# A change to a kernel

A Trainium2 kernel in raw Bass. Each change is traced through the code before it is run; then its result is given, and at the end why.

## The inputs

From the reference program:

~~~python
kernel_name = 'mk_prb_d1_jaxref_r4_b81d77'
~~~

The reference program's inputs, by name, type and shape:

~~~text
L0_attn_tokens: float32 [16, 512, 256]
L0_attn_Wqg: float32 [256, 1280]
L0_attn_Wkv: float32 [256, 1280]
L0_attn_Wout: float32 [1024, 256]
L0_ffn_router_weight: float32 [16, 256]
L0_ffn_e_bias: float32 [16]
L0_ffn_gate_w: float32 [16, 128, 256]
L0_ffn_up_w: float32 [16, 128, 256]
L0_ffn_down_w: float32 [16, 256, 128]
L0_ffn_sh_gate_w: float32 [256, 256]
L0_ffn_sh_up_w: float32 [256, 256]
L0_ffn_sh_down_w: float32 [256, 256]
~~~

## The kernel

This version passes the check below. Parts that the changes do not touch are left out, as marked.

~~~python
from contextlib import ExitStack
import concourse.bass as bass
from concourse import mybir
F32 = mybir.dt.float32
F16 = mybir.dt.float16
I32 = mybir.dt.int32
ALU = mybir.AluOpType
ACT = mybir.ActivationFunctionType
AX = mybir.AxisListType
P = 128
B, T, D = 16, 512, 256
H, DK, DV = 16, 16, 64
E, NG, GE = 16, 4, 4
ES = 2
EA = E + ES
NB = T // P
KD = D // P
NP_ = H // 2
QK_W = 2 * H * DK
V_AT = QK_W
G_AT = V_AT + H * DV
WA_W = G_AT + H * DV
# ... lines 23 to 26 left out
P_SCALE = 2.0 ** 14
V_SCALE = 2.0 ** 8
C_SCALE = 2.0 ** 8
AG_UNSCALE = 1.0 / (P_SCALE * V_SCALE)
# ... lines 31 to 34 left out
STEPS = NP_ * NB
ORDER = list(range(E, EA)) + list(range(E))
ROUTED = [e for e in ORDER if e < E]
# ... lines 38 to 50 left out
def plan_steps():
# ... lines 52 to 54 left out
    for s in range(STEPS):
# ... lines 56 to 60 left out
        steps.append(mine)
    steps[-1] += items[at:]
    return steps
# ... lines 64 to 79 stand in the diff
    seq += [("AV", STEPS - 1), ("G", 0)] + TAIL[:1] + [("N", NP_ - 1), ("G", 1)] + TAIL[1:3]
    seq += [("G", 2), ("WT", 0)] + TAIL[3:] + [("WB", 0), ("WB", 1)]
    for t in range(NP_):
        if t + 3 < NP_:
# ... lines 84 to 100 stand in the diff
HEAD_STEPS = 1 + RSQRT_STEPS + 4
def build_layer(nc, x, x_t, wa, w_gate, w_up, w_down, w_out, w_router, bias, ident, ident_h, sel, tri, out_t):
    with ExitStack() as ctx:
        def sb(name, shape, dt=F32):
            return ctx.enter_context(nc.sbuf_tensor(name, shape, dt))
        def sem(name):
            return ctx.enter_context(nc.semaphore(name))
        wa_h, wa_l = sb("wa_h", [P, KD, WA_W], F16), sb("wa_l", [P, KD, WA_W], F16)
# ... lines 109 to 112 left out
        wr = sb("wr", [P, KD, E])
        bias_sb = sb("bias_sb", [P, E])
        id32, id16 = sb("id32", [P, P]), sb("id16", [P, P], F16)
        sel16 = sb("sel16", [2 * H, H * DV], F16)
        pair_sel = sb("pair_sel", [P, 2])
        tri_sb = sb("tri_sb", [P, NG * NG])
        eps_qkv = sb("eps_qkv", [P, 1])
        inv_a, inv_m = sb("inv_a", [P, 1]), sb("inv_m", [P, 1])
# ... lines 121 to 127 left out
        x_sb = sb("x_sb", [P, NB, D])
        y_sb = sb("y_sb", [P, KD, T])
        xf = sb("xf", [P, KD, T])
        xh, xl = sb("xh", [P, KD, T], F16), sb("xl", [P, KD, T], F16)
        NR_, NH_ = 4, 4
        ring = sb("ring", [P, NR_, T])
        qk_raw = ring[:, :, :]
        ph, pl = sb("ph", [P, NH_, T], F16), sb("pl", [P, NH_, T], F16)
        wide = sb("wide", [P, NP_, T])
        v_raw = wide[:, :, :].rearrange("p (k a) t -> p k (a t)", k=NB)
        agg = wide
        qst, kst = sb("qst", [P, 2, 2 * T], F16), sb("kst", [P, 2, 2 * T], F16)
        qt, kt = sb("qt", [P, NP_, T], F16), sb("kt", [P, NP_, T], F16)
        vh, vl = sb("vh", [P, NB, H * DV], F16), sb("vl", [P, NB, H * DV], F16)
        sq = sb("sq", [P, 2, T])
        sg = sb("sg", [P, 2, T])
        gate_sb = sb("gate_sb", [P, 3, T])
        hf = sb("hf", [P, 2, T])
        hh, hl = sb("hh", [P, 2, T], F16), sb("hl", [P, 2, T], F16)
        ah, al = sb("ah", [P, 2, T], F16), sb("al", [P, 2, T], F16)
        ct, wt = sb("ct", [2 * E, T], F16), sb("wt", [2 * H, T], F16)
        cst, wst = sb("cst", [P, NB, 2 * E], F16), sb("wst", [P, NB, 2 * H], F16)
# ... lines 150 to 156 left out
        sc_s, sc_b, sc_m = (sb(f"sc_{c}", [P, NB, E]) for c in "sbm")
# ... lines 158 to 165 left out
        av = ctx.enter_context(nc.psum_tensor("av", [P, T], F32))
        acc = [ctx.enter_context(nc.psum_tensor(f"acc{n}", [P, T], F32)) for n in range(KD)]
        wk = [ctx.enter_context(nc.psum_tensor(f"wk{n}", [P, T], F32)) for n in range(NW)]
        x_loaded, res_loaded, stored = sem("x_loaded"), sem("res_loaded"), sem("stored")
        work_full = sem("work_full")
        sim_full, relu_done, square_done = sem("sim_full"), sem("relu_done"), sem("square_done")
        ph_done, pl_done, av_step = sem("ph_done"), sem("pl_done"), sem("av_step")
        agg_done, agg_sq_done = sem("agg_done"), sem("agg_sq_done")
        down_done, y_done = sem("down_done"), sem("y_done")
        ln_step, xn_done, xf_done = sem("ln_step"), sem("xn_done"), sem("xf_done")
        xh_done, xl_done = sem("xh_done"), sem("xl_done")
        raw_done, rawsq_done, norm_done = sem("raw_done"), sem("rawsq_done"), sem("norm_done")
# ... lines 178 to 180 left out
        v_hi, v_lo = sem("v_hi"), sem("v_lo")
        score_done, route_step, ct_done = sem("score_done"), sem("route_step"), sem("ct_done")
        silu_done, sgc_done = sem("silu_done"), sem("sgc_done")
        hf_done, h_hi, h_lo = sem("hf_done"), sem("h_hi"), sem("h_lo")
        n_done, th_done, wt_done = sem("n_done"), sem("th_done"), sem("wt_done")
        gsilu_done, gate_done, gw_done = sem("gsilu_done"), sem("gate_done"), sem("gw_done")
        a_done, a_hi, a_lo = sem("a_done"), sem("a_hi"), sem("a_lo")
        out_mm = sem("out_mm")
# ... lines 189 to 201 stand in the diff
                "R": (score_done, 1, 1),
                "QK": (raw_done, 3 * NB, n + 1),
                "V": (raw_done, 3 * NB, NB + n + 1),
# ... lines 205 to 210 left out
                "G": (gsilu_done, NP_, n + 1),
                "WT": (wt_done, 1, 1),
                "WB": (gw_done, NP_, n + 1),
                "X": (xf_done, NB, n + 1),
# ... lines 215 to 227 stand in the diff
                body(b, False)
            body(B - 1, True)
        block = ctx.enter_context(nc.Block())
        @block.sync
        def _(sp):
            def load_x(b):
                sp.wait_ge(work_full, filled(b - 1, ("X", NB - 1)))
                sp.dma_start(x_sb[:, :, :], x[b].rearrange("(k p) d -> p k d", p=P)).then_inc(x_loaded, 16)
            load_x(0)
            def body(b, last):
# ... lines 238 to 241 left out
                sp.wait_ge(y_done, upto(b, KD, KD))
                sp.dma_start(out_t[b].rearrange("(m p) t -> p m t", p=P), y_sb[:, :, :]).then_inc(stored, 16)
            rounds(sp, body)
            sp.wait_ge(stored, 16 * B)
        @block.vector
        def _(dve):
            v = nc.vector
            class Chain:
                def __init__(self, s, b, per):
                    self.s, self.b, self.per, self.n = s, b, per, 0
                def __call__(self, ins):
                    ins.then_inc(self.s, 1)
                    self.n += 1
                    dve.wait_ge(self.s, self.b * self.per + self.n)
                def end(self):
                    assert self.n == self.per, (self.n, self.per)
# ... lines 258 to 288 left out
            def tokens_lo(b):
                dve.wait_ge(xf_done, upto(b, NB, NB))
                dve.wait_ge(xh_done, upto(b, 1, 1))
                dve.wait_ge(work_full, filled(b - 1, ("G", NP_ - 1)))
                v.tensor_tensor(xl[:, :, :], xf[:, :, :], xh[:, :, :], ALU.subtract).then_inc(xl_done, 1)
            def sums(b, n):
                dve.wait_ge(rawsq_done, upto(b, 3 * NB, n + 1))
                if n < NB:
                    v.tensor_reduce(qn_a[:, n, :], sq[:, n % 2, :].rearrange("p (h d) -> p h d", d=DK), AX.X,
                                    ALU.add).then_inc(norm_done, 1)
                else:
                    k, half = (n - NB) // 2, (n - NB) % 2
                    v.tensor_reduce(vn_a[:, k, half * 8:half * 8 + 8],
                                    sq[:, n % 2, :].rearrange("p (h d) -> p h d", d=DV), AX.X,
                                    ALU.add).then_inc(norm_done, 1)
            def norms_begin(b, which):
                if which == "qk":
                    dve.wait_ge(qkn_done, upto(b, NB, 0))
                    dve.wait_ge(norm_done, upto(b, 3 * NB, NB))
                    link, a, y = Chain(qn_step, b, 1 + RSQRT_STEPS), qn_a, qn_y
                else:
                    dve.wait_ge(vn_done, upto(b, 2 * NB, 0))
                    dve.wait_ge(norm_done, upto(b, 3 * NB, 3 * NB))
# ... lines 312 to 315 left out
            def norms_round(link, which):
                a, y, t = (qn_a, qn_y, qn_t) if which == "qk" else (vn_a, vn_y, vn_t)
                newton(link, a[:, :, :], y[:, :, :], t[:, :, :])
            def unit_qk(b, k):
                dve.wait_ge(raw_done, upto(b, 3 * NB, k + 1))
                blk = qk_raw[:, k, :].rearrange("p (h d) -> p h d", d=DK)
                v.scalar_tensor_tensor(out=blk, in0=blk, scalar=QK_SCALE,
                                       in1=qn_y[:, k, :].unsqueeze(2).to_broadcast([P, 2 * H, DK]),
                                       op0=ALU.mult, op1=ALU.mult).then_inc(qkn_done, 1)
            def unit_v(b, n):
                k, half = n // 2, n % 2
                dve.wait_ge(raw_done, upto(b, 3 * NB, NB + n + 1))
                blk = v_raw[:, k, half * T:half * T + T].rearrange("p (h d) -> p h d", d=DV)
                v.scalar_tensor_tensor(out=blk, in0=blk, scalar=V_SCALE,
                                       in1=vn_y[:, k, half * 8:half * 8 + 8].unsqueeze(2).to_broadcast([P, 8, DV]),
                                       op0=ALU.mult, op1=ALU.mult).then_inc(vn_done, 1)
            def turned(b, n):
                k, c = n // 4, n % 4
# ... lines 334 to 340 stand in the diff
                dve.wait_ge(score_done, upto(b, 1, 1))
                link(tt(sc_b[:, :, :], sc_s[:, :, :], bias_sb[:, :].unsqueeze(1).to_broadcast([P, NB, E]), ALU.add))
                two = sc_b[:, :, :].rearrange("p k (g a c) -> p (k g) a c", a=2, c=2)
                link(tt(pmax[:, :, :], two[:, :, :, 0], two[:, :, :, 1], ALU.max))
                link(tt(pmin[:, :, :], two[:, :, :, 0], two[:, :, :, 1], ALU.min))
                link(tt(g_a[:, :], pmax[:, :, 0], pmax[:, :, 1], ALU.max))
                link(tt(g_b[:, :], pmax[:, :, 0], pmax[:, :, 1], ALU.min))
                link(tt(g_c[:, :], pmin[:, :, 0], pmin[:, :, 1], ALU.max))
                link(tt(g_b[:, :], g_b[:, :], g_c[:, :], ALU.max))
                link(tt(g_s[:, :], g_a[:, :], g_b[:, :], ALU.add))
            def route_masks(b, link):
# ... lines 352 to 364 left out
            def route_top(b, link):
# ... lines 366 to 375 left out
                for n, d in enumerate((1, 2, 4, 8)):
                    src, dst = pre[n % 2], pre[(n + 1) % 2]
# ... lines 378 to 383 left out
            def route_weights(b, link):
                link(tt(sc_s[:, :, :], sc_s[:, :, :], more[:, :, :], ALU.mult))
                link(v.tensor_reduce(cnt[:, :], sc_s[:, :, :], AX.X, ALU.add))
                link(v.tensor_scalar(cnt[:, :], cnt[:, :], EPS_TW, None, ALU.add))
                link(v.reciprocal(cnt[:, :], cnt[:, :]))
                link(v.scalar_tensor_tensor(out=sc_m[:, :, :], in0=sc_s[:, :, :], scalar=ROUTE_SCALE * C_SCALE,
                                            in1=cnt[:, :].unsqueeze(2).to_broadcast([P, NB, E]),
                                            op0=ALU.mult, op1=ALU.mult))
                dve.wait_ge(work_full, filled(b - 1, ("CT", 0)))
                link(v.tensor_copy(cst[:, :, 0:E], sc_m[:, :, :]))
                link(tt(cst[:, :, E:2 * E], sc_m[:, :, :], cst[:, :, 0:E], ALU.subtract))
            def probs(b, n):
                dve.wait_ge(square_done, upto(b, 2 * STEPS, n + 1))
                dve.wait_ge(av_step, upto(b, STEPS, n // 2 - 1))
                v.tensor_copy(ph[:, n % NH_, :], ring[:, n % NR_, :]).then_inc(ph_done, 1)
            def probs_lo(b, n):
                dve.wait_ge(ph_done, upto(b, 2 * STEPS, n + 1))
                v.tensor_tensor(pl[:, n % NH_, :], ring[:, n % NR_, :], ph[:, n % NH_, :],
                                ALU.subtract).then_inc(pl_done, 1)
            def weigh(b, e):
# ... lines 404 to 410 stand in the diff
                dve.wait_ge(silu_done, upto(b, EA, n + 1))
                if e < E:
                    dve.wait_ge(sgc_done, upto(b, E, ROUTED.index(e) + 1))
# ... lines 414 to 427 stand in the diff
                dve.wait_ge(n_done, upto(b, NP_, NP_))
                link(v.tensor_scalar(an_a[:, :, :], an_a[:, :, :], EPS_L2 ** 2, None, ALU.max))
                rsqrt(link, an_a[:, :, :], an_y[:, :, :], an_t[:, :, :])
                link(v.tensor_tensor(an_t[:, :, :], an_a[:, :, :], an_y[:, :, :], ALU.mult))
# ... lines 432 to 434 left out
                link(v.tensor_copy(wst[:, :, 0:H], an_a[:, :, :]))
                link(v.tensor_tensor(wst[:, :, H:2 * H], an_a[:, :, :], wst[:, :, 0:H], ALU.subtract))
                link.end()
# ... lines 438 to 444 stand in the diff
                dve.wait_ge(agg_done, upto(b, NP_, t + 1))
                v.scalar_tensor_tensor(out=agg[:, t, :], in0=agg[:, t, :], scalar=attn_scale[:, 0:1],
                                       in1=gate_sb[:, t % 3, :], op0=ALU.mult, op1=ALU.mult).then_inc(a_done, 1)
            def finish(b):
                dve.wait_ge(out_mm, upto(b, NP_, NP_))
                dve.wait_ge(res_loaded, upto(b, 16, 16))
# ... lines 451 to 471 stand in the diff
                sums(b, 5)
                norms_round(link_qk, "qk")
                norms_round(link_qk, "qk")
                link_qk.end()
# ... lines 476 to 503 stand in the diff
                    for n in (2 * s, 2 * s + 1):
# ... lines 505 to 511 stand in the diff
                head_norms(b, NP_ - 1)
                head_scales(b)
# ... lines 514 to 521 stand in the diff
        def _(act):
            a = nc.scalar.activation
            def turn_tokens(b, k):
                act.wait_ge(work_full, filled(b, ("X", k)))
                act.wait_ge(work_full, filled(b - 1, ("R", 0)))
# ... lines 527 to 562 stand in the diff
                    act.wait_ge(work_full, filled(b, ("T", 4 * k - 5)))
                else:
                    act.wait_ge(work_full, filled(b - 1, ("T", 4 * k + 11)))
                blk = qk_raw[:, k, :]
                for c, dst, dims in ((0, qst, 0), (1, kst, 1)):
                    src = blk[:, c * H * DK:(c + 1) * H * DK].rearrange("p (h d) -> p h d", d=DK)
                    src = src.unsqueeze(2).to_broadcast([P, H, 2, DK])
                    to = dst[:, k % 2, :].rearrange("p (h a c d) -> p h a c d", a=2, c=2, d=DK)
                    to = to[:, :, 0, :, :] if c == 0 else to[:, :, :, 0, :]
                    a(to, src, ACT.Copy).then_inc(qk_hi, 1)
            def split_hi_v(b, n):
                k, half = n // 2, n % 2
                act.wait_ge(vn_done, upto(b, 2 * NB, n + 1))
                act.wait_ge(av_step, upto(b, STEPS, 0))
                a(vh[:, k, half * T:half * T + T], v_raw[:, k, half * T:half * T + T], ACT.Copy).then_inc(v_hi, 1)
            def relu(b, n):
                act.wait_ge(sim_full, upto(b, 2 * STEPS, n + 1))
                act.wait_ge(pl_done, upto(b, 2 * STEPS, n - NR_ + 1))
                if n < NR_:
                    act.wait_ge(qk_lo, upto(b, 2 * NB, 2 * NB))
                a(ring[:, n % NR_, :], sim[n % 2][:, :], ACT.Relu, scale=S_SCALE).then_inc(relu_done, 1)
            def square(b, n):
                act.wait_ge(relu_done, upto(b, 2 * STEPS, n + 1))
                a(ring[:, n % NR_, :], ring[:, n % NR_, :], ACT.Square).then_inc(square_done, 1)
            def silu(b, e):
# ... lines 588 to 613 stand in the diff
            def expert_item(b, kind, e):
                if kind == "g":
                    silu(b, e)
# ... lines 617 to 647 stand in the diff
                gate(b, 1)
                act.wait_ge(an_step, upto(b, HEAD_STEPS, HEAD_STEPS - 3))
                nc.scalar.activation(th[:, :, :], an_t[:, :, :], ACT.Tanh).then_inc(th_done, 1)
                for kind, e in TAIL[1:3]:
                    expert_item(b, kind, e)
# ... lines 653 to 659 stand in the diff
                    act.wait_ge(a_done, upto(b, NP_, t + 1))
                    act.wait_ge(out_mm, upto(b, NP_, t - 1))
# ... lines 662 to 670 stand in the diff
            tt = nc.gpsimd.tensor_tensor
            def split_lo_qk(b, k):
                for c, dst in ((0, qst), (1, kst)):
                    pool.wait_ge(qk_hi, upto(b, 2 * NB, 2 * k + c + 1))
                    src = qk_raw[:, k, c * H * DK:(c + 1) * H * DK].rearrange("p (h d) -> p h d", d=DK)
                    src = src.unsqueeze(2).to_broadcast([P, H, 2, DK])
                    to = dst[:, k % 2, :].rearrange("p (h a c d) -> p h a c d", a=2, c=2, d=DK)
# ... lines 678 to 702 stand in the diff
                    pool.wait_ge(a_hi, upto(b, NP_, t + 1))
                    pool.wait_ge(out_mm, upto(b, NP_, t - 1))
                    tt(al[:, t % 2, :], agg[:, t, :], ah[:, t % 2, :], ALU.subtract).then_inc(a_lo, 1)
            rounds(pool, body)
        @block.tensor
        def _(pe):
            mm, turn = nc.tensor.matmul, nc.tensor.transpose
            def products(dst, w_parts, x_parts, first=True, last=True):
                (w_h, w_l), (x_h, x_l) = w_parts, x_parts
                terms = [(w, x_h) for w in (w_h, w_l)] + [(w_h, x_l)]
                n = len(terms) * len(w_h)
                i = 0
                for w, xx in terms:
                    for k in range(len(w_h)):
                        ins = mm(dst, w[k], xx[k], start=first and i == 0, stop=last and i == n - 1)
                        i += 1
                return ins
            def turn_tokens(b, k):
# ... lines 721 to 734 stand in the diff
                pe.wait_ge(xh_done, upto(b, 1, 1))
# ... lines 736 to 742 stand in the diff
            def turn_qk(b, n):
                k, c = n // 4, n % 4
                pe.wait_ge(qk_lo, upto(b, 2 * NB, 2 * k + (1 if c < 2 else 2)))
# ... lines 746 to 757 stand in the diff
                if s == 0:
                    pe.wait_ge(qk_turned, upto(b, 4 * NB, 4 * NB))
                for half in range(2):
                    n = 2 * s + half
                    pe.wait_ge(relu_done, upto(b, 2 * STEPS, n - 1))
# ... lines 763 to 765 left out
            def values(b, s):
                pair, j = s // NB, s % NB
                pe.wait_ge(pl_done, upto(b, 2 * STEPS, 2 * s + 2))
                if pair == 0:
                    pe.wait_ge(v_lo, upto(b, 2 * NB, 2 * (j + 1)))
                if j == 0:
                    pe.wait_ge(agg_done, upto(b, NP_, pair))
# ... lines 773 to 778 left out
                ins.then_inc(av_step, 1)
            def head_sums(b, t):
# ... lines 781 to 787 stand in the diff
                n = ORDER.index(e)
                cols = slice(e * P, (e + 1) * P)
                if kind == "c":
# ... lines 791 to 803 stand in the diff
                else:
                    pe.wait_ge(h_hi, upto(b, EA, n + 1))
                    pe.wait_ge(h_lo, upto(b, EA, n + 1))
                    if n == 0:
                        pe.wait_ge(y_done, upto(b, KD, 0))
                    for m in range(KD):
                        mc = slice(m * P, (m + 1) * P)
                        ins = products(acc[m][:, :], ([down_h[:, e, mc]], [down_l[:, e, mc]]),
                                       ([hh[:, n % 2, :]], [hl[:, n % 2, :]]), first=(n == 0), last=False)
                    ins.then_inc(down_done, 1)
# ... lines 814 to 826 stand in the diff
                for m in range(KD):
                    mc = slice(m * P, (m + 1) * P)
# ... lines 829 to 849 stand in the diff
                        values(b, n)
                    elif kind == "N":
# ... lines 852 to 856 left out
                    elif kind == "WT":
                        pe.wait_ge(an_step, upto(b, HEAD_STEPS, HEAD_STEPS))
                        turn_small(b, ("WT", 0), wst)
                    elif kind == "WB":
                        spread(b, n)
# ... lines 862 to 868 stand in the diff
                  attn_scale, out_scale):
    with ExitStack() as ctx:
        def sb(name, shape, dt=F32):
            return ctx.enter_context(nc.sbuf_tensor(name, shape, dt))
        def sem(name):
            return ctx.enter_context(nc.semaphore(name))
        raw = {"wa": sb("raw_wa", [P, KD * WA_W]), "gate": sb("raw_gate", [P, KD * EA * P]),
# ... lines 876 to 886 left out
        power, scale = sb("power", [P, 3]), sb("scale", [P, 3])
# ... lines 888 to 899 left out
        def _(sp):
# ... lines 901 to 904 left out
        def _(act):
# ... lines 906 to 1016 left out
~~~

## The check

Each version is built for the chip and then run in the instruction-level simulator with its race detector on. The run must end, and the outputs must be finite and agree with the reference within bounds. A version can fail by a data race, a semaphore race, a deadlock, NaN or inf, wrong values, a read of memory that it has not written, or a refusal by the build. The simulator fills memory that was never written with NaN and refuses most reads of bytes that still belong to an earlier tile.

## Change 1, to the kernel above

~~~diff
--- before.py
+++ after.py
@@ -64,16 +64,17 @@
 HEAD = ITEMS[:HEAD_ITEMS]
 PLAN = plan_steps()
 TAIL = ITEMS[len(ITEMS) - TAIL_ITEMS:]
+ROUTE_AT = (11, 14, 17, 20)
+NEXT_AT = {6: [("X", 0), ("X", 1)], 7: [("X", 2), ("X", 3)], 9: [("R", 0)]}
+AHEAD = ("X", "R", "QK", "CT")
 def pe_order():
-    seq = [("R", 0)] + [("QK", k) for k in range(NB)] + [("V", n) for n in range(2 * NB)]
+    seq = [("V", n) for n in range(2 * NB)]
     for k in range(NB):
         seq += HEAD[k:k + 1] + [("T", 4 * k + c) for c in range(4)]
-        if k == NB - 2:
-            seq.append(("CT", 0))
     for s in range(STEPS):
         seq.append(("S", s))
-        seq += PLAN[s]
-        if s % NB == 1 and s > NB:
+        seq += PLAN[s] + NEXT_AT.get(s, [])
+        if s % NB == 2 and s > NB:
             seq.append(("N", s // NB - 1))
         if s >= 1:
             seq.append(("AV", s - 1))
@@ -84,17 +85,17 @@
             seq.append(("G", t + 3))
         if t + 2 < NP_:
             seq.append(("WB", t + 2))
-        if t == NP_ - 1:
-            seq += [("X", k) for k in range(NB)]
+        if t >= NP_ - 2:
+            seq.append(("QK", t - (NP_ - 2)))
         seq.append(("O", t))
-    return seq
+    return seq + [("QK", 2), ("QK", 3), ("CT", 0)]
 def work_order():
     return [key for key in pe_order() if key[0] not in ("S", "AV", "d", "O")]
 ORDERED = work_order()
 WORK = {key: n for n, key in enumerate(ORDERED)}
+FIRST = [key for key in ORDERED if key[0] in AHEAD]
 NW = 3
 PER = len(WORK)
-FIRST = NB
 assert PER % NW == 0
 RSQRT_STEPS = 11
 ROUTE_STEPS = 34
@@ -189,13 +190,19 @@
         def upto(b, per, c):
             return max(b * per + c, 0) if isinstance(b, int) else b * per + c
         def filled(b, key):
-            if key[0] == "X":
-                return upto(b, PER, key[1] + 1)
-            return upto(b, PER, FIRST + WORK[key] + 1)
-        def bank(key):
-            return wk[(FIRST + WORK[key]) % NW]
-        def bank16(key):
-            return bank(key)[:, :].bitcast(F16)
+            if isinstance(b, int) and b < 0:
+                return 0
+            if key[0] not in AHEAD:
+                return upto(b, PER, len(FIRST) + WORK[key] + 1)
+            if isinstance(b, int) and b == 0:
+                return FIRST.index(key) + 1
+            return upto(b - 1, PER, len(FIRST) + WORK[key] + 1)
+        def bank(b, key):
+            if key[0] in AHEAD and isinstance(b, int) and b == 0:
+                return wk[FIRST.index(key) % NW]
+            return wk[(len(FIRST) + WORK[key]) % NW]
+        def bank16(b, key):
+            return bank(b, key)[:, :].bitcast(F16)
         def read(b, key):
             kind, n = key
             s, per, count = {
@@ -215,13 +222,18 @@
             }[kind]
             return s, upto(b, per, count)
         def bank_read(b, key):
-            if key[0] == "X":
-                if key[1] >= NW:
-                    return read(b, ("X", key[1] - NW))
-                return read(b - 1, ORDERED[WORK[key] - NW])
-            if WORK[key] >= NW:
-                return read(b, ORDERED[WORK[key] - NW])
-            return read(b, ("X", WORK[key] + NB - NW))
+            if key[0] in AHEAD:
+                b = b - 1
+            if isinstance(b, int) and b < 0:
+                n = FIRST.index(key) - NW
+                return read(0, FIRST[n]) if n >= 0 else (xf_done, 0)
+            n = WORK[key] - NW
+            if n >= 0:
+                before = ORDERED[n]
+                return read(b + 1 if before[0] in AHEAD else b, before)
+            if isinstance(b, int) and b == 0:
+                return read(0, FIRST[n])
+            return read(b if ORDERED[n][0] in AHEAD else b - 1, ORDERED[n])
         def rounds(eng, body):
             body(0, False)
             with eng.Fori(1, B - 1) as b:
@@ -334,7 +346,7 @@
                 dve.wait_ge(work_full, filled(b, ("T", n)))
                 dve.wait_ge(sim_full, upto(b, 2 * STEPS, 0))
                 dst = (qt if c < 2 else kt)[:, 4 * (c % 2):4 * (c % 2) + 4, k * P:(k + 1) * P]
-                ins = v.tensor_copy(dst, bank16(("T", n))[:, 0:T].rearrange("p (m t) -> p m t", m=4))
+                ins = v.tensor_copy(dst, bank16(b, ("T", n))[:, 0:T].rearrange("p (m t) -> p m t", m=4))
                 ins.then_inc(qk_turned, 1)
             tt = v.tensor_tensor
             def route_groups(b, link):
@@ -404,7 +416,7 @@
                 n = ORDER.index(e)
                 dve.wait_ge(silu_done, upto(b, EA, n + 1))
                 dve.wait_ge(work_full, filled(b, ("c", e)))
-                v.tensor_tensor(sg[:, n % 2, :], sg[:, n % 2, :], bank(("c", e))[:, :],
+                v.tensor_tensor(sg[:, n % 2, :], sg[:, n % 2, :], bank(b, ("c", e))[:, :],
                                 ALU.mult).then_inc(sgc_done, 1)
             def hidden(b, e):
                 n = ORDER.index(e)
@@ -414,14 +426,14 @@
                 dve.wait_ge(work_full, filled(b, ("u", e)))
                 dve.wait_ge(h_lo, upto(b, EA, n - 1))
                 dve.wait_ge(h_hi, upto(b, EA, n - 1))
-                ins = v.scalar_tensor_tensor(out=hf[:, n % 2, :], in0=bank(("u", e))[:, :],
+                ins = v.scalar_tensor_tensor(out=hf[:, n % 2, :], in0=bank(b, ("u", e))[:, :],
                                              scalar=(up_routed if e < E else up_shared)[:, 0:1],
                                              in1=sg[:, n % 2, :], op0=ALU.mult, op1=ALU.mult)
                 ins.then_inc(hf_done, 1)
             def head_norms(b, t):
                 dve.wait_ge(work_full, filled(b, ("N", t)))
                 ins = v.tensor_copy(an_a[:, :, 2 * t:2 * t + 2],
-                                    bank(("N", t))[:, 0:2 * NB].rearrange("p (k h) -> p k h", h=2))
+                                    bank(b, ("N", t))[:, 0:2 * NB].rearrange("p (k h) -> p k h", h=2))
                 ins.then_inc(n_done, 1)
             def head_scales(b):
                 link = Chain(an_step, b, HEAD_STEPS)
@@ -438,7 +450,7 @@
             def gated(b, t):
                 dve.wait_ge(work_full, filled(b, ("WB", t)))
                 dve.wait_ge(gate_done, upto(b, NP_, t + 1))
-                ins = v.tensor_tensor(gate_sb[:, t % 3, :], gate_sb[:, t % 3, :], bank(("WB", t))[:, :], ALU.mult)
+                ins = v.tensor_tensor(gate_sb[:, t % 3, :], gate_sb[:, t % 3, :], bank(b, ("WB", t))[:, :], ALU.mult)
                 ins.then_inc(gw_done, 1)
             def gated2(b, t):
                 dve.wait_ge(gw_done, upto(b, NP_, t + 1))
@@ -451,21 +463,25 @@
                 for m in range(KD):
                     v.scalar_tensor_tensor(out=y_sb[:, m, :], in0=acc[m][:, :], scalar=out_scale[:, 0:1],
                                            in1=y_sb[:, m, :], op0=ALU.mult, op1=ALU.add).then_inc(y_done, 1)
-            layernorm(0)
             def expert_item(b, kind, e):
                 if kind == "g" and e < E:
                     weigh(b, e)
                 if kind == "u":
                     hidden(b, e)
+            def route(b):
+                link = Chain(route_step, b, ROUTE_STEPS)
+                yield route_groups(b, link)
+                yield route_masks(b, link)
+                yield route_top(b, link)
+                yield route_weights(b, link)
+                link.end()
+            layernorm(0)
+            tokens_lo(0)
+            for _ in route(0):
+                pass
             def body(b, last):
-                tokens_lo(b)
-                link = Chain(route_step, b, ROUTE_STEPS)
-                sums(b, 0)
-                route_groups(b, link)
-                sums(b, 1)
-                route_masks(b, link)
-                sums(b, 2)
-                sums(b, 3)
+                for n in range(NB):
+                    sums(b, n)
                 link_qk = norms_begin(b, "qk")
                 sums(b, 4)
                 norms_round(link_qk, "qk")
@@ -476,28 +492,27 @@
                 for k in range(NB):
                     unit_qk(b, k)
                     sums(b, 6 + k)
-                route_top(b, link)
+                for n in range(4):
+                    turned(b, n)
                 sums(b, 10)
-                route_weights(b, link)
-                link.end()
                 sums(b, 11)
                 link_v = norms_begin(b, "v")
-                for n in range(4):
-                    turned(b, n)
                 for kind, e in HEAD[:2]:
                     expert_item(b, kind, e)
-                for _ in range(3):
-                    norms_round(link_v, "v")
+                norms_round(link_v, "v")
+                for n in range(4, 8):
+                    turned(b, n)
+                norms_round(link_v, "v")
+                norms_round(link_v, "v")
                 link_v.end()
-                for n in range(4, 4 * NB):
+                for n in range(8, 4 * NB):
                     turned(b, n)
                     if n % 4 < 2:
-                        unit_v(b, n // 4 * 2 - 2 + n % 4)
+                        unit_v(b, n // 4 * 2 - 4 + n % 4)
                     if n % 4 == 3:
                         for kind, e in HEAD[n // 4 + 1:n // 4 + 2]:
                             expert_item(b, kind, e)
-                for n in range(2 * NB - 2, 2 * NB):
-                    unit_v(b, n)
+                next_route = route(b + 1)
                 for s in range(STEPS):
                     for n in (2 * s, 2 * s + 1):
                         probs(b, n)
@@ -505,7 +520,14 @@
                         probs_lo(b, n)
                     for kind, e in PLAN[s]:
                         expert_item(b, kind, e)
-                    if s % NB == 1 and s > NB:
+                    if s < 2:
+                        unit_v(b, NB + 2 * s)
+                        unit_v(b, NB + 2 * s + 1)
+                    if s == 3 and not last:
+                        layernorm(b + 1)
+                    if s in ROUTE_AT and not last:
+                        next(next_route)
+                    if s % NB == 2 and s > NB:
                         head_norms(b, s // NB - 1)
                 for kind, e in TAIL[:1]:
                     expert_item(b, kind, e)
@@ -514,8 +536,8 @@
                 for t in range(NP_):
                     gated(b, t)
                     gated2(b, t)
-                    if t == 0 and not last:
-                        layernorm(b + 1)
+                    if t == NP_ - 2 and not last:
+                        tokens_lo(b + 1)
                 finish(b)
             rounds(dve, body)
         @block.scalar
@@ -527,36 +549,39 @@
                 act.wait_ge(xh_done, upto(b, 1, 0))
                 act.wait_ge(xl_done, upto(b, 1, 0))
                 ins = a(xf[:, :, k * P:(k + 1) * P],
-                        wk[k % NW][:, 0:KD * P].rearrange("p (m t) -> p m t", m=KD), ACT.Copy)
+                        bank(b, ("X", k))[:, 0:KD * P].rearrange("p (m t) -> p m t", m=KD), ACT.Copy)
                 ins.then_inc(xf_done, 1)
-            for k in range(NB):
-                turn_tokens(0, k)
-            def raw(b):
+            def tokens_hi(b):
                 act.wait_ge(xf_done, upto(b, NB, NB))
                 act.wait_ge(work_full, filled(b - 1, ("G", NP_ - 1)))
                 a(xh[:, :, :], xf[:, :, :], ACT.Copy).then_inc(xh_done, 1)
+            def router_scores(b):
                 act.wait_ge(work_full, filled(b, ("R", 0)))
                 act.wait_ge(route_step, upto(b, ROUTE_STEPS, 0))
-                a(sc_s[:, :, :], bank(("R", 0))[:, 0:NB * E].rearrange("p (k e) -> p k e", e=E),
+                a(sc_s[:, :, :], bank(b, ("R", 0))[:, 0:NB * E].rearrange("p (k e) -> p k e", e=E),
                   ACT.Sigmoid).then_inc(score_done, 1)
-                act.wait_ge(a_hi, upto(b, NP_, 0))
-                act.wait_ge(a_lo, upto(b, NP_, 0))
-                act.wait_ge(pl_done, upto(b, 2 * STEPS, 0))
-                for n in range(3 * NB):
-                    if 2 * NB <= n < 2 * NB + 2:
-                        split_hi_qk(b, n - 2 * NB)
-                    key = ("QK", n) if n < NB else ("V", n - NB)
-                    act.wait_ge(work_full, filled(b, key))
-                    act.wait_ge(norm_done, upto(b, 3 * NB, n - 1))
-                    if n == 0:
-                        act.wait_ge(work_full, filled(b - 1, ("N", NP_ - 1)))
-                    a(sq[:, n % 2, :], bank(key)[:, :], ACT.Square).then_inc(rawsq_done, 1)
-                    if n < NB:
-                        dst = qk_raw[:, n, :]
-                    else:
-                        k, half = (n - NB) // 2, (n - NB) % 2
-                        dst = v_raw[:, k, half * T:half * T + T]
-                    a(dst, bank(key)[:, :], ACT.Copy).then_inc(raw_done, 1)
+            def raw(b, n):
+                key = ("QK", n) if n < NB else ("V", n - NB)
+                act.wait_ge(work_full, filled(b, key))
+                if n < 2:
+                    act.wait_ge(work_full, filled(b - 1, ("N", NP_ - 1)))
+                act.wait_ge(norm_done, upto(b, 3 * NB, n - 1))
+                a(sq[:, n % 2, :], bank(b, key)[:, :], ACT.Square).then_inc(rawsq_done, 1)
+                if n < NB:
+                    act.wait_ge(pl_done, upto(b, 2 * STEPS, 0))
+                    dst = qk_raw[:, n, :]
+                else:
+                    k, half = (n - NB) // 2, (n - NB) % 2
+                    act.wait_ge(a_hi, upto(b - 1, NP_, n - NB + 1))
+                    act.wait_ge(a_lo, upto(b - 1, NP_, n - NB + 1))
+                    dst = v_raw[:, k, half * T:half * T + T]
+                a(dst, bank(b, key)[:, :], ACT.Copy).then_inc(raw_done, 1)
+            for k in range(NB):
+                turn_tokens(0, k)
+            tokens_hi(0)
+            router_scores(0)
+            raw(0, 0)
+            raw(0, 1)
             def split_hi_qk(b, k):
                 act.wait_ge(qkn_done, upto(b, NB, k + 1))
                 if k >= 2:
@@ -588,26 +613,32 @@
                 n = ORDER.index(e)
                 act.wait_ge(work_full, filled(b, ("g", e)))
                 act.wait_ge(hf_done, upto(b, EA, n - 1))
-                ins = a(sg[:, n % 2, :], bank(("g", e))[:, :], ACT.Silu, scale=inv_m[:, 0:1])
+                ins = a(sg[:, n % 2, :], bank(b, ("g", e))[:, :], ACT.Silu, scale=inv_m[:, 0:1])
                 ins.then_inc(silu_done, 1)
             def hidden_hi(b, n):
                 act.wait_ge(hf_done, upto(b, EA, n + 1))
                 act.wait_ge(down_done, upto(b, EA, n - 1))
                 a(hh[:, n % 2, :], hf[:, n % 2, :], ACT.Copy).then_inc(h_hi, 1)
-            def take_heads(b, t):
-                act.wait_ge(av_step, upto(b, STEPS, NB * (t + 1)))
+            def square_heads(b, t, src=None):
                 if t >= 2:
                     act.wait_ge(work_full, filled(b, ("N", t - 2)))
                 else:
                     act.wait_ge(norm_done, upto(b, 3 * NB, 3 * NB))
-                a(sq[:, t % 2, :], av[:, :], ACT.Square, scale=AG_UNSCALE).then_inc(agg_sq_done, 1)
+                if src is None:
+                    act.wait_ge(agg_done, upto(b, NP_, t + 1))
+                    a(sq[:, t % 2, :], agg[:, t, :], ACT.Square, scale=AG_UNSCALE).then_inc(agg_sq_done, 1)
+                else:
+                    act.wait_ge(av_step, upto(b, STEPS, NB * (t + 1)))
+                    a(sq[:, t % 2, :], src, ACT.Square, scale=AG_UNSCALE).then_inc(agg_sq_done, 1)
+            def take_heads(b, t):
+                act.wait_ge(av_step, upto(b, STEPS, NB * (t + 1)))
                 act.wait_ge(v_lo, upto(b, 2 * NB, 2 * NB))
                 act.wait_ge(v_hi, upto(b, 2 * NB, 2 * NB))
                 a(agg[:, t, :], av[:, :], ACT.Copy).then_inc(agg_done, 1)
             def gate(b, t):
                 act.wait_ge(work_full, filled(b, ("G", t)))
                 act.wait_ge(a_done, upto(b, NP_, t - 2))
-                ins = a(gate_sb[:, t % 3, :], bank(("G", t))[:, :], ACT.Silu, scale=inv_a[:, 0:1])
+                ins = a(gate_sb[:, t % 3, :], bank(b, ("G", t))[:, :], ACT.Silu, scale=inv_a[:, 0:1])
                 ins.then_inc(gsilu_done, 1)
                 act.wait_ge(gsilu_done, upto(b, NP_, t + 1))
                 a(gate_sb[:, t % 3, :], gate_sb[:, t % 3, :], ACT.Tanh).then_inc(gate_done, 1)
@@ -617,31 +648,49 @@
                 if kind == "u" and ORDER.index(e) >= 1:
                     hidden_hi(b, ORDER.index(e) - 1)
             def whole(b, last):
-                raw(b)
+                for n in range(2, 8):
+                    raw(b, n)
+                    if n == NB + 1:
+                        act.wait_ge(work_full, filled(b, ("CT", 0)))
+                        act.wait_ge(work_full, filled(b - 1, ("c", ROUTED[-1])))
+                        a(ct[:, :], bank16(b, ("CT", 0))[0:2 * E, 0:T], ACT.Copy).then_inc(ct_done, 1)
+                split_hi_qk(b, 0)
+                raw(b, 8)
+                split_hi_qk(b, 1)
+                for n in range(9, 3 * NB):
+                    raw(b, n)
                 expert_item(b, *HEAD[0])
                 split_hi_qk(b, 2)
                 expert_item(b, *HEAD[1])
-                split_hi_v(b, 0)
                 split_hi_qk(b, 3)
                 expert_item(b, *HEAD[2])
+                expert_item(b, *HEAD[3])
+                split_hi_v(b, 0)
                 split_hi_v(b, 1)
-                act.wait_ge(work_full, filled(b, ("CT", 0)))
-                act.wait_ge(work_full, filled(b - 1, ("c", ROUTED[-1])))
-                a(ct[:, :], bank16(("CT", 0))[0:2 * E, 0:T], ACT.Copy).then_inc(ct_done, 1)
-                expert_item(b, *HEAD[3])
-                for n in range(2, 2 * NB):
-                    split_hi_v(b, n)
+                split_hi_v(b, 2)
+                split_hi_v(b, 3)
                 for s in range(STEPS):
+                    if s % NB == 1 and s > NB:
+                        take_heads(b, s // NB - 1)
                     for n in (2 * s, 2 * s + 1):
                         relu(b, n)
                     for n in (2 * s, 2 * s + 1):
                         square(b, n)
-                    if s % NB == 1 and s > NB:
-                        take_heads(b, s // NB - 1)
                     for kind, e in PLAN[s]:
                         expert_item(b, kind, e)
+                    if s < 2:
+                        split_hi_v(b, NB + 2 * s)
+                        split_hi_v(b, NB + 2 * s + 1)
+                    if s % NB == 1 and s > NB:
+                        square_heads(b, s // NB - 1)
+                    for key in NEXT_AT.get(s, []):
+                        if key[0] == "X" and not last:
+                            turn_tokens(b + 1, key[1])
+                        elif not last:
+                            router_scores(b + 1)
                 for kind, e in TAIL[:1]:
                     expert_item(b, kind, e)
+                square_heads(b, NP_ - 1, av[:, :])
                 take_heads(b, NP_ - 1)
                 gate(b, 0)
                 hidden_hi(b, EA - 1)
@@ -653,7 +702,7 @@
                 gate(b, 2)
                 act.wait_ge(work_full, filled(b, ("WT", 0)))
                 act.wait_ge(work_full, filled(b - 1, ("WB", NP_ - 1)))
-                nc.scalar.activation(wt[:, :], bank16(("WT", 0))[0:2 * H, 0:T], ACT.Copy).then_inc(wt_done, 1)
+                nc.scalar.activation(wt[:, :], bank16(b, ("WT", 0))[0:2 * H, 0:T], ACT.Copy).then_inc(wt_done, 1)
                 for kind, e in TAIL[3:]:
                     expert_item(b, kind, e)
                 for t in range(NP_):
@@ -662,9 +711,10 @@
                     a(ah[:, t % 2, :], agg[:, t, :], ACT.Copy).then_inc(a_hi, 1)
                     if t + 3 < NP_:
                         gate(b, t + 3)
-                if not last:
-                    for k in range(NB):
-                        turn_tokens(b + 1, k)
+                    if t == NP_ - 3 and not last:
+                        tokens_hi(b + 1)
+                    if t > NP_ - 3 and not last:
+                        raw(b + 1, t - (NP_ - 2))
             rounds(act, whole)
         @block.gpsimd
         def _(pool):
@@ -678,25 +728,31 @@
                     hi, lo = ((to[:, :, 0, :, :], to[:, :, 1, :, :]) if c == 0
                               else (to[:, :, :, 0, :], to[:, :, :, 1, :]))
                     tt(lo, src, hi, ALU.subtract).then_inc(qk_lo, 1)
+            def split_lo_v(b, n):
+                k, half = n // 2, n % 2
+                pool.wait_ge(v_hi, upto(b, 2 * NB, n + 1))
+                pool.wait_ge(av_step, upto(b, STEPS, 0))
+                sl = slice(half * T, half * T + T)
+                tt(vl[:, k, sl], v_raw[:, k, sl], vh[:, k, sl], ALU.subtract).then_inc(v_lo, 1)
             def body(b, last):
                 def hidden_lo(n):
                     pool.wait_ge(h_hi, upto(b, EA, n + 1))
                     pool.wait_ge(down_done, upto(b, EA, n - 1))
                     tt(hl[:, n % 2, :], hf[:, n % 2, :], hh[:, n % 2, :], ALU.subtract).then_inc(h_lo, 1)
-                for k in range(3):
+                for k in range(NB):
                     split_lo_qk(b, k)
-                for n in range(2 * NB):
-                    if n == 1:
-                        split_lo_qk(b, 3)
-                    if n == 2:
-                        hidden_lo(0)
-                    k, half = n // 2, n % 2
-                    pool.wait_ge(v_hi, upto(b, 2 * NB, n + 1))
-                    pool.wait_ge(av_step, upto(b, STEPS, 0))
-                    sl = slice(half * T, half * T + T)
-                    tt(vl[:, k, sl], v_raw[:, k, sl], vh[:, k, sl], ALU.subtract).then_inc(v_lo, 1)
-                for kind, e in [it for s in range(STEPS) for it in PLAN[s]] + TAIL:
-                    if kind == "u" and ORDER.index(e) >= 1:
+                hidden_lo(0)
+                for n in range(NB):
+                    split_lo_v(b, n)
+                for s in range(STEPS):
+                    for kind, e in PLAN[s]:
+                        if kind == "u":
+                            hidden_lo(ORDER.index(e) - 1)
+                    if s < 2:
+                        split_lo_v(b, NB + 2 * s)
+                        split_lo_v(b, NB + 2 * s + 1)
+                for kind, e in TAIL:
+                    if kind == "u":
                         hidden_lo(ORDER.index(e) - 1)
                 hidden_lo(EA - 1)
                 for t in range(NP_):
@@ -721,14 +777,14 @@
                 pe.wait_ge(xn_done, upto(b, NB, k + 1))
                 pe.wait_ge(*bank_read(b, ("X", k)))
                 for m in range(KD):
-                    ins = turn(wk[k % NW][:, m * P:(m + 1) * P], x_sb[:, k, m * P:(m + 1) * P], id32[:, :])
+                    ins = turn(bank(b, ("X", k))[:, m * P:(m + 1) * P], x_sb[:, k, m * P:(m + 1) * P], id32[:, :])
                 ins.then_inc(work_full, 1)
             def router(b):
                 pe.wait_ge(xf_done, upto(b, NB, NB))
                 pe.wait_ge(*bank_read(b, ("R", 0)))
                 for k in range(NB):
                     for m in range(KD):
-                        ins = mm(bank(("R", 0))[:, k * E:(k + 1) * E], xf[:, m, k * P:(k + 1) * P], wr[:, m, :],
+                        ins = mm(bank(b, ("R", 0))[:, k * E:(k + 1) * E], xf[:, m, k * P:(k + 1) * P], wr[:, m, :],
                                  start=(m == 0), stop=(m == KD - 1))
                 ins.then_inc(work_full, 1)
             def project(b, key, k, lo, width):
@@ -736,7 +792,7 @@
                 pe.wait_ge(xl_done, upto(b, 1, 1))
                 pe.wait_ge(*bank_read(b, key))
                 blk, cols = slice(k * P, (k + 1) * P), slice(lo, lo + width)
-                ins = products(bank(key)[:, 0:width], ([xh[:, m, blk] for m in range(KD)],
+                ins = products(bank(b, key)[:, 0:width], ([xh[:, m, blk] for m in range(KD)],
                                                        [xl[:, m, blk] for m in range(KD)]),
                                ([wa_h[:, m, cols] for m in range(KD)], [wa_l[:, m, cols] for m in range(KD)]))
                 ins.then_inc(work_full, 1)
@@ -746,12 +802,12 @@
                 pe.wait_ge(*bank_read(b, ("T", n)))
                 src = (qst if c < 2 else kst)[:, k % 2, (c % 2) * T:(c % 2) * T + T]
                 for m in range(4):
-                    ins = turn(bank16(("T", n))[:, m * P:(m + 1) * P], src[:, m * P:(m + 1) * P], id16[:, :])
+                    ins = turn(bank16(b, ("T", n))[:, m * P:(m + 1) * P], src[:, m * P:(m + 1) * P], id16[:, :])
                 ins.then_inc(work_full, 1)
             def turn_small(b, key, src):
                 pe.wait_ge(*bank_read(b, key))
                 for k in range(NB):
-                    ins = turn(bank16(key)[0:2 * E, k * P:(k + 1) * P], src[:, k, :], id16[:, :])
+                    ins = turn(bank16(b, key)[0:2 * E, k * P:(k + 1) * P], src[:, k, :], id16[:, :])
                 ins.then_inc(work_full, 1)
             def scores(b, s):
                 pair, j = s // NB, s % NB
@@ -781,7 +837,7 @@
                 pe.wait_ge(agg_sq_done, upto(b, NP_, t + 1))
                 pe.wait_ge(*bank_read(b, ("N", t)))
                 for k in range(NB):
-                    ins = mm(bank(("N", t))[:, 2 * k:2 * k + 2], sq[:, t % 2, k * P:(k + 1) * P], pair_sel[:, :],
+                    ins = mm(bank(b, ("N", t))[:, 2 * k:2 * k + 2], sq[:, t % 2, k * P:(k + 1) * P], pair_sel[:, :],
                              start=True, stop=True)
                 ins.then_inc(work_full, 1)
             def item(b, kind, e):
@@ -791,13 +847,13 @@
                     pe.wait_ge(ct_done, upto(b, 1, 1))
                     pe.wait_ge(*bank_read(b, (kind, e)))
                     for half in range(2):
-                        ins = mm(bank((kind, e))[64 * half:64 * half + 64, :], sel16[:, e * DV:(e + 1) * DV], ct[:, :],
+                        ins = mm(bank(b, (kind, e))[64 * half:64 * half + 64, :], sel16[:, e * DV:(e + 1) * DV], ct[:, :],
                                  start=True, stop=True)
                     ins.then_inc(work_full, 1)
                 elif kind in "gu":
                     pe.wait_ge(*bank_read(b, (kind, e)))
                     wh, wl = (gate_h, gate_l) if kind == "g" else (up_h, up_l)
-                    ins = products(bank((kind, e))[:, :], ([wh[:, m, cols] for m in range(KD)],
+                    ins = products(bank(b, (kind, e))[:, :], ([wh[:, m, cols] for m in range(KD)],
                                                            [wl[:, m, cols] for m in range(KD)]),
                                    ([xh[:, m, :] for m in range(KD)], [xl[:, m, :] for m in range(KD)]))
                     ins.then_inc(work_full, 1)
@@ -814,13 +870,13 @@
             def gates(b, t):
                 pe.wait_ge(*bank_read(b, ("G", t)))
                 cols = slice(G_AT + t * P, G_AT + (t + 1) * P)
-                products(bank(("G", t))[:, :], ([wa_h[:, m, cols] for m in range(KD)],
+                products(bank(b, ("G", t))[:, :], ([wa_h[:, m, cols] for m in range(KD)],
                                                 [wa_l[:, m, cols] for m in range(KD)]),
                          ([xh[:, m, :] for m in range(KD)], [xl[:, m, :] for m in range(KD)])).then_inc(work_full, 1)
             def spread(b, t):
                 pe.wait_ge(wt_done, upto(b, 1, 1))
                 pe.wait_ge(*bank_read(b, ("WB", t)))
-                mm(bank(("WB", t))[:, :], sel16[:, t * P:(t + 1) * P], wt[:, :], start=True,
+                mm(bank(b, ("WB", t))[:, :], sel16[:, t * P:(t + 1) * P], wt[:, :], start=True,
                    stop=True).then_inc(work_full, 1)
             def output(b, t):
                 pe.wait_ge(a_lo, upto(b, NP_, t + 1))
@@ -829,21 +885,24 @@
                     ins = products(acc[m][:, :], ([wo_h[:, t, mc]], [wo_l[:, t, mc]]),
                                    ([ah[:, t % 2, :]], [al[:, t % 2, :]]), first=False, last=(t == NP_ - 1))
                 ins.then_inc(out_mm, 1)
-            for k in range(NB):
-                turn_tokens(0, k)
+            def ahead(b, kind, n):
+                if kind == "X":
+                    turn_tokens(b, n)
+                elif kind == "R":
+                    router(b)
+                elif kind == "QK":
+                    project(b, (kind, n), n, 0, QK_W)
+                else:
+                    pe.wait_ge(route_step, upto(b, ROUTE_STEPS, ROUTE_STEPS))
+                    turn_small(b, ("CT", 0), cst)
+            for kind, n in FIRST:
+                ahead(0, kind, n)
             def body(b, last):
                 for kind, n in pe_order():
-                    if kind == "R":
-                        router(b)
-                    elif kind == "QK":
-                        project(b, (kind, n), n, 0, QK_W)
-                    elif kind == "V":
+                    if kind == "V":
                         project(b, (kind, n), n // 2, V_AT + (n % 2) * T, T)
                     elif kind == "T":
                         turn_qk(b, n)
-                    elif kind == "CT":
-                        pe.wait_ge(route_step, upto(b, ROUTE_STEPS, ROUTE_STEPS))
-                        turn_small(b, ("CT", 0), cst)
                     elif kind == "S":
                         scores(b, n)
                     elif kind == "AV":
@@ -862,7 +921,7 @@
                     elif kind == "O":
                         output(b, n)
                     elif not last:
-                        turn_tokens(b + 1, n)
+                        ahead(b + 1, kind, n)
             rounds(pe, body)
 def split_weights(nc, x, wa, w_gate, w_up, w_down, w_out, w_router, bias, ident, ident_h, sel, tri, parts,
                   wr, bias_sb, id32, id16, sel16, pair_sel, tri_sb, eps_qkv, inv_a, inv_m, up_routed, up_shared,
~~~

### Trace

1. Hunks in diff order.
   - Constants and `pe_order`: QK, R, X and CT leave their old places. X0–X3 and R go into steps 6, 7 and 9, QK0–3 and CT to the end of the round, and N from `s % NB == 1` to 2.
   - `FIRST` becomes a list of ahead keys.
   - `filled`, `bank`, `bank16`, `bank_read`: new count, bank and previous-reader rules for `work_full` and `wk`.
   - DVE: bank arguments; route as a generator run for `b + 1` at steps 11, 14, 17, 20; `layernorm(b + 1)` at step 3; `tokens_lo(b + 1)` at t = 6; `turned` and `unit_v` moved.
   - ACT: `raw` per index, `tokens_hi`, `router_scores`, `square_heads` split from `take_heads`, CT copy after `raw(5)`, V splits moved.
   - Pool: `split_lo_v` interleaved with `hidden_lo`.
   - PE: bank arguments, `ahead`, a prologue over `FIRST`, and `ahead(b + 1, ...)` unless last.

2. Counts. NP_ = 8, STEPS = 32, NW = 3. Work keys: V 8, T 16, N 8, G 8, WT 1, WB 8, X 4, R 1, QK 4, CT 1, plus g and u for 18 experts and c for 16 (52, if each occurs once): 111, and 111 % 3 = 0. `FIRST` is X0..X3, R, QK0..QK3, CT, length 10. A key at position W of round b is produced as number b*111 + 10 + W + 1, and its bank is (10 + W) % 3. An ahead key of round b+1 is produced in round b, and `filled` uses `b - 1` for that. The formulas agree, provided PE really makes every increment.

3. Prologue. QK0 has FIRST index 5 and waits for the reader of X2; QK3 for QK0's `raw`; CT for QK1's `raw(0, 1)`. ACT issues `turn_tokens` four times, `tokens_hi(0)`, `router_scores(0)`, `raw(0, 0)`, `raw(0, 1)`, and DVE runs `layernorm(0)`, `tokens_lo(0)`, `route(0)`. CT's `route_step` wait of 34 is met by `route(0)`. QK3 needs `raw(0, 0)`, which needs only QK0. No cycle.

4. Round start. V0 waits for QK2's reader, V1 for QK3's, V2 for `ct_done`. ACT copies CT right after `raw(5)`, which reads V1, so V2 follows. V7 needs `raw(8)`, which needs `norm_done` 7, met by `sums` 0–6. T0 and T1 need `raw(10)` and `raw(11)`, and `raw(11)` needs `norm_done` 10; DVE has issued `sums` 0–9 before `turned(b, 0)`. This closes.

5. DVE now starts its last `turned` loop at 8, so `HEAD[2]` is no longer visited there (formerly at n = 7). Does a read vanish? DVE's `expert_item` acts only on a routed g or on a u. The list is built in left-out lines, so whether `HEAD[2]` is a shared g is not printed. ACT and Pool fit the order g16, u16, g17, u17, under which nothing is lost. The verdict does not lean on this.

6. Aliases. `agg` is `wide`, and V block n−4 is `agg[n-4]`; `raw` waits `a_hi` and `a_lo` at `upto(b - 1, NP_, n - NB + 1)`. `take_heads` waits `v_lo` and `v_hi` at 8 before writing. `qk_raw` is `ring`, and `raw` waits `pl_done` for the whole earlier round. `sq` is guarded by `filled(b - 1, ("N", NP_ - 1))` for n < 2. `square_heads` reads `agg[t]` after `agg_done`, and `gated2` can rewrite it only after `n_done` 8, which follows N and therefore `agg_sq_done`. These close.

7. `xh` and `xl` are rewritten after `filled(b, ("G", 7))`. G7 comes after every item of the round on PE, and the Trainium skill (the TensorE page) states that matmuls start and complete in program order. `xf` for b+1 waits on R, `xh_done` and `xl_done` of b. QK0 at t = 6 needs `tokens_lo(b + 1)`, which DVE issues after `gated2(b, 6)`; ACT's `tokens_hi(b + 1)` comes at t = 5. O6 and O7 do not feed these. This closes for rounds with a successor.

8. The last round. `rounds` ends with `body(B - 1, True)`, so b = 15, last = True. On PE the X, R, QK and CT keys fall to `elif not last: ahead(b + 1, kind, n)`, so nothing is issued and `work_full` is not incremented. Formerly the X keys were the last counted keys of a round, with only O behind them, so omitting them shifted no count. Now X0 and X1 sit in step 6 with N0 behind them, X2 and X3 in step 7 and R in step 9. Is any later key of round 15 still counted as though they had happened?

9. `filled(15, ("N", 0))` is 15*111 + 10 + WORK[N0] + 1, and WORK[N0] includes X0 and X1. `work_order` drops only S, AV, d and O, and has no notion of `last`. When PE completes N0 in round 15 the semaphore stands two below that number. DVE's `head_norms(15, 0)` therefore waits for two further work items. After step 9 the deficit is five.

10. Can PE run far enough ahead to make up the deficit? The key three positions after X0 or X1 takes its wait from `bank_read`. With b = 15 and `before = ORDERED[n]` an X key, `return read(b + 1 if before[0] in AHEAD else b, before)` gives (`xf_done`, 16*4 + k + 1), which is 65 or more.

11. Who can raise `xf_done` to 65? Only ACT's `turn_tokens`: four times in the prologue, and four times in each round under `key[0] == "X" and not last`. That totals 4 + 15*4 = 64. Round 15 adds none.

12. Is a live key certain to meet such a wait? After X0, X1, N0 come the works of `PLAN[7]`, then X2 and X3, then later plans. The exact plan is left out, but some live key has an ahead key three places before it: the run X2, X3 is two long, R stands alone, and N, G, WT and WB keys of the round follow in any case. PE waits at the first such key for a value never produced. No clear of `xf_done` or compensating increment appears in the printed PE body, and the left-out dispatch lines sit among the N, WT and WB branches while the ahead kinds reach the final `elif`.

13. Consequence. PE stops in round 15, so the remaining scores and AV steps, O and `out_mm` never come; DVE's `finish(15)` never runs and SP's `wait_ge(stored, 16 * B)` stays unmet. Even apart from PE's own wait, DVE's N0 read would wait on a count two too high.

14. Remaining places. `next(next_route)` is called four times, reaching the fourth yield after `route_weights`; only the final assertion is skipped. `cst` waits `filled(b, ("CT", 0))`, met by the CT already issued. Pool's order matches ACT's for `v_hi` and `h_hi`. Scratch used by `layernorm` lies in left-out lines and is not judged.

15. Weighing. The earlier rounds trace clean in the printed lines, with `HEAD[2]` and the `layernorm` scratch as unseen points. The last round's missing X and R increments, together with the `xf_done` wait of at least 65 against a maximum of 64, hold on every schedule. The forecast is a hang in the final round, with PE waiting on `xf_done` and DVE or ACT on `work_full`.

Verdict before the run: it deadlocks (chance of passing: 3 in 100).

### Result

The version deadlocked.

~~~text
DeadlockException: Deadlock detected!
simulate(): machine quiescent with 18 timeline(s) still parked — deadlock:
  The program has branches, so an instruction said to be still to come may never run.
  Core 0: PE is stuck at I-9521 (Matmult, kernel.py:773): xf_done (Sem129) is 64 and must be >= 65. Everything found on this core that adds to it has run; ACT I-4541 (Activation, kernel.py:551) is the last in program order.
  Core 0: SP is stuck at I-244 (DMACopy, kernel.py:255): y_done (Sem126) is 30 and must be >= 32. DVE I-3364 (TensorScalarPtr, kernel.py:464) would add 1, but comes 271 instructions after I-2901, where DVE is stuck; 1 more instruction would add to it.
  Core 0: ACT is stuck at I-5441 (EventSemaphore, just before kernel.py:6
~~~

## Trying a fix

Steps 8 to 11 found it: PE's line, `xf_done` 64 against 65, is the X0 wait of round 15. SP's `y_done` 30 against 32 follows. `filled`, `bank` and `bank_read` must number the last round over its live keys alone; the ACT line is cut.

~~~diff
--- before.py
+++ after.py
@@ -95,4 +95,5 @@
 WORK = {key: n for n, key in enumerate(ORDERED)}
 FIRST = [key for key in ORDERED if key[0] in AHEAD]
+LAST_WORK = [key for key in ORDERED if key[0] not in AHEAD]
 NW = 3
 PER = len(WORK)
@@ -190,9 +191,13 @@
         def upto(b, per, c):
             return max(b * per + c, 0) if isinstance(b, int) else b * per + c
+        def sequence(b, key):
+            if isinstance(b, int) and b == B - 1 and key[0] not in AHEAD:
+                return LAST_WORK
+            return ORDERED
         def filled(b, key):
             if isinstance(b, int) and b < 0:
                 return 0
             if key[0] not in AHEAD:
-                return upto(b, PER, len(FIRST) + WORK[key] + 1)
+                return upto(b, PER, len(FIRST) + sequence(b, key).index(key) + 1)
             if isinstance(b, int) and b == 0:
                 return FIRST.index(key) + 1
@@ -201,5 +206,5 @@
             if key[0] in AHEAD and isinstance(b, int) and b == 0:
                 return wk[FIRST.index(key) % NW]
-            return wk[(len(FIRST) + WORK[key]) % NW]
+            return wk[(len(FIRST) + sequence(b, key).index(key)) % NW]
         def bank16(b, key):
             return bank(b, key)[:, :].bitcast(F16)
@@ -228,7 +233,7 @@
                 n = FIRST.index(key) - NW
                 return read(0, FIRST[n]) if n >= 0 else (xf_done, 0)
-            n = WORK[key] - NW
+            n = sequence(b, key).index(key) - NW
             if n >= 0:
-                before = ORDERED[n]
+                before = sequence(b, key)[n]
                 return read(b + 1 if before[0] in AHEAD else b, before)
             if isinstance(b, int) and b == 0:
~~~

Round 15 now counts and rotates banks over issued work only. V0 to V2 still follow QK2, QK3 and CT, and earlier rounds keep their numbers. The new risk is that live keys in step 6 and later wait on different earlier readers; their order resembles that around N1 and later, so a cycle is unlikely. Wrong values or a race in the last round's tail could still have been hidden. Chance of passing: 86 in 100.

The patched version passed the check.

The pass confirms the last round's numbering: every live key now counts, picks its bank and finds its earlier reader from work that PE issues. The patch cures the fault and gives up none of the moved work; rounds before the last keep their waits. No run tested the `filled`, `bank` and `bank_read` hunks apart, so none is proven alone. The "must" above is too strict for `bank`: by the code, the old banks could stay if `bank_read` went back to the last issued user of the same bank (not run). The patched version was not run on a chip.

## Why change 1 failed

The rule is in the code: a wait is met only by increments that are issued, so counts and previous readers have to be taken from the work a round really does, unless compensating increments are issued for what it skips. Before the change the keys that the last round omits stood behind its other counted work, which protected the numbering. A chip run would be harmed; the Trainium skill's page on debugging hangs names unsatisfiable semaphore waits as a usual cause of a kernel-level hang (not run).

The trace in hindsight. The forecast of a hang in the final round was right. Steps 10 and 11 decided it and hold. Step 12 could not name the live key, because `plan_steps` is left out; line 773 of the message, counted from the hunk headers, is the `mm` in `products`, so the key that waits for X0's reader is a g or u item, the next work key after N0. Step 5 rested on the unprinted item order, and step 14 left the `layernorm` scratch open; the patched version touches neither, and its pass settles both for the simulator only. Step 15's "DVE or ACT on `work_full`" is not confirmed by the printed part of the message. The short `work_full` count of steps 9 and 13 is mended in the patched version too, through `filled`.

To carry over. When work for the next round is moved into the middle of a round and skipped in the last one, recompute the last round's counts, banks and previous-reader lookups from what is really issued there.
